# A change to a kernel

A Trainium2 kernel in raw Bass for eight cores. Each change is traced through the code before it is run; then its result is given, and at the end why.

## The inputs

The reference program's inputs, by name, type and shape, before any split over the cores:

~~~text
x: float32 [2, 128, 256]
ctx_1024: float32 [2, 2048, 128]
L0_xattn_Wq: float32 [256, 2048]
L0_xattn_Wk: float32 [128, 2048]
L0_xattn_Wv: float32 [128, 2048]
L0_xattn_Wo: float32 [2048, 256]
L0_xattn_gq: float32 [128]
L0_xattn_gk: float32 [128]
L0_attn_w_in: float32 [256, 768]
L0_attn_b_in: float32 [768]
L0_attn_w_out: float32 [256, 256]
L0_attn_b_out: float32 [256]
L0_ffn_w1: float32 [1024, 256]
L0_ffn_b1: float32 [1024]
L0_ffn_ln_g: float32 [1024]
L0_ffn_ln_b: float32 [1024]
L0_ffn_w2: float32 [256, 1024]
L0_ffn_b2: float32 [256]
L1_xattn_Wq: float32 [256, 256]
L1_xattn_bq: float32 [256]
L1_xattn_Wk: float32 [128, 256]
L1_xattn_bk: float32 [256]
L1_xattn_Wv: float32 [128, 256]
L1_xattn_bv: float32 [256]
L1_xattn_Wkv_dca: float32 [128, 512]
L1_xattn_bkv_dca: float32 [512]
L1_xattn_qn_w: float32 [16]
L1_xattn_qn_b: float32 [16]
L1_xattn_kn_w: float32 [16]
L1_xattn_kn_b: float32 [16]
L1_xattn_kn_dca_w: float32 [16]
L1_xattn_kn_dca_b: float32 [16]
L1_xattn_Wo: float32 [256, 256]
L1_xattn_bo: float32 [256]
L1_attn_qkv: float32 [256, 768]
L1_attn_o_proj: float32 [256, 256]
L1_attn_gamma: float32 [256]
L1_attn_beta: float32 [256]
L1_ffn_router_w: float32 [16, 256]
L1_ffn_expert_bias: float32 [16]
L1_ffn_gate_proj: float32 [16, 256, 224]
L1_ffn_up_proj: float32 [16, 256, 224]
L1_ffn_down_proj: float32 [16, 224, 256]
~~~

## The kernel

This version passes the check below. Parts that the changes do not touch are left out, as marked.

~~~python
from contextlib import ExitStack
import numpy as np
import concourse.bass as bass
from concourse import mybir
F32 = mybir.dt.float32
F32R = mybir.dt.float32r
BF16 = mybir.dt.bfloat16
ALU = mybir.AluOpType
ACT = mybir.ActivationFunctionType
AX = mybir.AxisListType
P = 128
EPS = 1e-5
def build(nc, a, out):
    B, S, D = a["x"].shape
    KV = a["ctx_1024"].shape[1]
    C = a["ctx_1024"].shape[2]
    H = 16
    HD0 = a["L0_xattn_gq"].shape[0]
    NC = KV // P
    KC = D // P
# ... lines 21 to 25 left out
    with ctx:
# ... lines 27 to 30 left out
        ps = ctx.enter_context(nc.psum_tensor("ps", [P, 8, 512], F32))
# ... lines 32 to 89 left out
        HD = D // H
        QUAD_ROWS = 32
# ... lines 92 to 106 left out
        SA_VW = HD + 2
# ... lines 108 to 153 left out
        TILE = P // HD
        KBLOCKS = H // TILE * NC // 4
        TBLOCKS = NC // 4
# ... lines 157 to 173 left out
        xb_khi = [at("xb_khi0", 64 * KB, [P, NC * P], F32R), at("xb_khi1", 32 * KB, [P, NC * P], F32R)]
        xb_k = [at("xb_k0", 72 * KB, [P, NC * P]), at("xb_k1", 112 * KB, [P, NC * P])]
        xb_klo = [at("xb_klo0", 72 * KB, [P, NC * P], F32R), at("xb_klo1", 112 * KB, [P, NC * P], F32R)]
# ... lines 177 to 180 left out
        xb_gain = sb("xb_gain", [P, 2, HD])
# ... lines 182 to 189 left out
        xb_qhi = at("xb_qhi", 80 * KB, [P, 2, 2, S], F32R)
        xb_qlo = at("xb_qlo", 82 * KB, [P, 2, 2, S], F32R)
        pair_mask = sb("pair_mask", [P, 2])
        xb_q = at("xb_q", 104 * KB, [P, D])
        xb_t = at("xb_t", 105 * KB, [P, D])
        xb_qk = at("xb_qk", 106 * KB, [P, D])
# ... lines 196 to 207 left out
        xb_s32 = sb("xb_s32", [P, 4, KC * H])
        xb_d32 = at("xb_d32", 102.5 * KB, [P, 4, H])
        xb_den = sb("xb_den", [P, H])
        def quarter(ap, r):
            return ap.rearrange("p (g r n) -> p g r n", r=4, n=P)[:, :, r, :]
        def v_heads(c):
            return xb_v[:, c:c + 2, HD - 1:HD - 1 + H * VW].rearrange("p c (h d) -> p c h d", d=VW)[:, :, :, 0:HD]
        def heads(ap):
            return ap.rearrange("p (h d) -> p h d", d=HD)
        SCORE_BANKS = (4, 6, 2)
# ... lines 218 to 262 left out
        semaphores = {
            "x_loaded": "DMA: x",
            "ctx_loaded": "DMA: the context's first four chunks",
            "ctx_rest_loaded": "DMA: its other chunks",
            "wk_loaded": "DMA: Wk of the first quarter of the heads",
            "wk2_loaded": "DMA: Wk of the second quarter",
            "wq_loaded": "DMA: Wq of the first half of the heads",
            "wq2_loaded": "DMA: Wq of the second half",
            "small_loaded": "DMA: the causal mask in the order of this core's rows, the gains of q and k",
            "wvo_loaded": "DMA: Wv and Wo",
            "out_done": "DMA: the output is in DRAM",
            "const_made": "Pool: constants",
            "ident_ready": "Pool: the identity",
            "pool_chain": "Pool: its own last result",
            "dve_chain": "DVE: its own last result; the first is the operand of products that nobody reads",
# ... lines 278 to 280 left out
            "xT_psum": "TensorE: the normalised stream transposed, in bank 5 at first, then in bank 0",
            "xnT_ready": "ACT: it in SBUF",
            "x_updated": "DVE: a block added to a sequence of the stream",
            "y_psum": "TensorE: what a block adds to a sequence",
            "ctxT_psum": "TensorE: four context chunks transposed",
            "ctxT_hi_done": "ACT: their high part",
            "ctxT_lo_done": "DVE: their low part, the bank is read",
            "wk_split": "DVE: four heads of Wk, then of Wo in high and low parts",
            "wkT_psum": "TensorE: four heads of Wk transposed",
            "wkT_done": "ACT: them in SBUF",
            "q_psum": "TensorE: a group of q",
            "q_squared": "ACT: the high part of four heads of Wk, then the squares of a group of q",
            "q_ss_done": "DVE: their sums, q_sq is read",
            "q_rstd_done": "Pool: 1/RMS of a group of q",
            "qn_done": "DVE: the group over its RMS, the bank is read",
            "qT_psum": "TensorE: two heads of q transposed",
            "qT_done": "ACT: them in SBUF with the gains",
            "gains_done": "DVE: the gains' product, their largest, the shift of the scores",
            "q3_psum": "TensorE: two heads of q3",
            "q3_hi_done": "ACT: their high part",
            "q3_lo_done": "DVE: the low part of q3, then of the values, the bank is read",
            "k_psum": "TensorE: a group of k",
            "k_squared": "ACT: its squares, the bank is read",
            "k_ss_done": "DVE: their sums, half of sq is read",
# ... lines 305 to 307 left out
            "p_done": "ACT: their exponentials, s_sb is read",
            "pv_chunk": "TensorE: a step's sums, p_sb is read",
            "o_done": "DVE: a group of heads divided by its sums, the banks are read",
# ... lines 311 to 313 left out
            "aT_done": "ACT: their high part",
            "sa_w_loaded": "DMA: Wk of the other heads, then the self attention's weights",
            "mask_ready": "Pool: the masks",
            "sa_q_psum": "TensorE: half of k, then of q, transposed",
            "sa_qkT": "ACT: a half of q with its bias",
            "sa_v_psum": "TensorE: v",
            "sa_v_done": "ACT and DVE: v and its ones",
            "sa_km_done": "DVE: a half of k with its bias, once for each head of a pair",
            "sa_s_psum": "TensorE: four heads' scores",
            "sa_max_done": "DVE: the maxima of four heads, scaled",
            "sa_p_done": "ACT: four heads' exponentials",
            "sa_pT_psum": "TensorE: four heads of them transposed",
            "sa_pT_done": "DVE: those in SBUF, the bank is read",
            "sa_o_psum": "TensorE: all heads' sums in columns, then in rows",
            "sa_o_done": "DVE: the sums in SBUF, then divided",
# ... lines 329 to 331 left out
            "ffb_loaded": "DMA: its biases and gains",
            "wabs_done": "ACT: a weight matrix's sizes summed in each partition",
            "small_psum": "TensorE: the gains in a row, their largest everywhere, the mean sizes everywhere",
            "wq_quant": "DVE: the scales, then each third of a matrix's rounding",
            "wqT_loaded": "DMA: the first, then the second ternary weights transposed",
            "ff_ss_done": "ACT: the squares of a half of the normed inner stream summed",
            "ff_r_done": "Pool: the factor of the layernorm and 1/RMS of its result, then the stream with the outer bias, then 1/RMS of the second quantisation's rows",
            "ff_q_done": "DVE: the stream rounded, then a half of the inner stream",
            "ff_qT_psum": "TensorE: a part of it transposed",
            "ff_qT_done": "DVE: it clipped, in bf16",
            "ff_h_psum": "TensorE: a half of the inner products",
            "ff_h_done": "DVE: a half scaled, with its bias, then a half times 1 + tanh, twice its silu",
            "ff_silu": "ACT: the tanh of half of it",
            "ff_gelu": "ACT: a half's gelu",
            "ff_lnvar": "DVE: mean and variance of the inner layernorm",
            "ff_lnrstd": "Pool: its 1/deviation",
            "ff_normed": "DVE: a half through the inner layernorm",
            "xb_wkv_loaded": "DMA: the second cross attention's weights of k and v, its gains, q's bias, k's and v's in a row, then its weights of q",
            "xb_d_loaded": "DMA: the last rows, their weights, the output's and the biases of k and v everywhere",
            "xb_w_split": "DVE: the weights of k (centred) and v in high and low parts, then k's bias centred",
            "xb_q_ready": "DVE: q's gains times k's and the shift of the scores, then Wq and bq centred",
            "xb_bk_psum": "TensorE: k's bias in a column",
            "xb_bk_done": "ACT: it in SBUF, the bank is read",
            "xb_k_psum": "TensorE: a block of centred k, transposed",
            "xb_k_sq": "ACT: its squares",
            "xb_k_kept": "ACT: the block with its bias in SBUF, its bank is read",
            "xb_k_var": "TensorE: the means of four blocks' squares over the heads, a block in each quadrant",
            "xb_k_dev": "ACT: the deviations of four blocks, the bank is read",
            "xb_k_rstd": "DVE: their reciprocals, then the low part of them with a block's in its own columns",
            "xb_rk_done": "ACT: a block's reciprocals in its own columns, then the high part of all four",
            "xb_k_spread": "TensorE: four blocks' reciprocals at a quarter of their keys, in all rows of the heads",
            "xb_k_norm": "DVE: those quarters of the blocks times them, the bank is read",
            "xb_k_high": "ACT, for the last four DVE: their high part",
            "xb_k_low": "Pool, for the last four DVE: their low part, in place of the blocks",
            "xb_v_psum": "TensorE: two chunks of v",
# ... lines 367 to 373 stand in the diff
            "xb_qk_done": "DVE: q times k's gains",
            "xb_qT_psum": "TensorE: it transposed, eight heads in a bank's quarter",
            "xb_qT_high": "DVE: eight heads' high part, even and odd heads apart",
            "xb_qT_low": "DVE: their low part",
            "xb_s_psum": "TensorE: four heads' scores with two chunks",
            "xb_p_done": "ACT: their exponentials, the banks are read",
            "xb_pv_done": "TensorE: their sums, xb_p is read",
            "xb_oh_done": "DVE: four heads' sums in SBUF, the bank is read",
            "xb_ohT_psum": "TensorE: them transposed",
            "xb_o_done": "DVE: four heads divided (their bank is read), or half of the heads added to the last rows' part",
            "xb_oT_psum": "TensorE: half of the heads transposed",
            "xb_oT_done": "DVE: them in SBUF",
            "xb_last_psum": "TensorE: the next step for the last rows, in the bank that holds no sums",
            "xb_last_copied": "DVE: that result (k and q one after the other) in SBUF",
            "xb_kd_ss": "DVE: the last rows' squares of k summed",
            "xb_kd_rstd": "Pool: 1/deviation of their k",
            "xb_kdm_done": "DVE: their k and v masked head by head",
            "xb_sd_centred": "DVE: their scores less the maxima, bank 0 is read",
            "xb_pd_exp": "ACT: the exponentials of those",
            "xb_pd_done": "DVE: their probabilities",
            "xb_od_done": "DVE: their part of the heads with v's bias, bank 1 is read",
            "sb_w_loaded": "DMA: the single-headed attention's weights",
            "sb_w_psum": "TensorE: Wq, Wk or Wv of it transposed, then Wq times Wk transposed, then Wv times Wo",
            "sb_w_done": "ACT: that in SBUF, its bank is read",
            "sb_vo_done": "DVE: the single head\'s product of v and o in SBUF",
            "sb_rstd_done": "Pool: the factor of its two norms",
            "sb_psum": "TensorE: its next product",
            "sb_act": "ACT: its next result",
            "sb_dve": "DVE: its next result",
# ... lines 403 to 405 left out
            "mo_psum": "TensorE: the router transposed, then its scores",
            "mo_act": "ACT: the router's weights, the normalised rows transposed, then its exponentials",
            "mo_centred": "DVE: the router's scores less their maxima",
# ... lines 409 to 411 left out
            "mo_silu": "ACT: silu of its gates",
            "mo_a_done": "DVE: times its ups and the experts' weights",
            "mo_aT_psum": "TensorE: that transposed",
            "mo_aT_done": "ACT: it in SBUF, the bank is read",
            "mo_down_psum": "TensorE: a group through its downs, mo_aT's half is read; the last one: the sums of all quadrants' experts",
            "mo_y_done": "DVE: those in SBUF, then the rows with the quadrants' sum added",
        }
        M = {name: sem(name) for name in semaphores}
        block = ctx.enter_context(nc.Block())
        @block.sync
        def _(sp):
            def load_context(first, last, loaded):
                sp.dma_start(ctx_nat[:, first:last, 0:C],
                             a["ctx_1024"][0].rearrange("(p c) d -> p c d", c=NC)[:, first:last, :]).then_inc(M[loaded], 16)
# ... lines 426 to 459 left out
            for j in range(KC):
                for q in range(P // QUAD_ROWS):
                    first = q % 2 * 2 * QUAD_ROWS + j * QUAD_ROWS
                    sp.dma_start(w_out[first:first + QUAD_ROWS, q // 2, :],
                                 a["L0_attn_w_out"][j * P + q * QUAD_ROWS:j * P + (q + 1) * QUAD_ROWS, :]).then_inc(M["sa_w_loaded"], 16)
# ... lines 465 to 486 left out
            def down_weights(first, last):
                for e in range(first, last, 2):
# ... lines 489 to 503 left out
            sp.wait_ge(M["xb_k_psum"], KBLOCKS)
# ... lines 505 to 512 left out
            sp.wait_ge(M["sb_w_psum"], 1)
# ... lines 514 to 516 left out
            sp.wait_ge(M["sb_w_psum"], 5)
# ... lines 518 to 526 left out
        def _(pool):
            links = [0]
            def chained(ins):
                links[0] += 1
                ins.then_inc(M["pool_chain"], 1)
                pool.wait_ge(M["pool_chain"], links[0])
# ... lines 533 to 572 left out
            for g in range(TBLOCKS):
                rows = head_rows[g * QUAD_ROWS:(g + 1) * QUAD_ROWS, :]
# ... lines 575 to 591 left out
            def k_low(b):
                r = b % 4
                pool.wait_ge(M["xb_k_high"], b + 1)
                pool.tensor_tensor(quarter(xb_klo[b // 4][:, :], r), quarter(xb_k[b // 4][:, :], r), quarter(xb_khi[b // 4][:, :], r).bitcast(F32), ALU.subtract).then_inc(M["xb_k_low"], 1)
# ... lines 596 to 623 left out
        def _(act):
            def xnT_copy(k):
                act.wait_ge(M["xT_psum"], k + 1)
                act.activation(xnT[:, :, :], ps[:, (5, 0, 6)[k], 0:KC * B * S].rearrange("p (k s) -> p k s", k=KC), ACT.Copy).then_inc(M["xnT_ready"], 1)
            def context_high(j):
                act.wait_ge(M["ctxT_psum"], j + 1)
                act.activation(ctxT_hi[:, 4 * j:4 * j + 4, :], ps[:, CTX_BANKS[j], :], ACT.Copy).then_inc(M["ctxT_hi_done"], 1)
            def query_part(c):
# ... lines 632 to 638 left out
                elif c < 6:
                    for j in (2 * (c - 4), 2 * (c - 4) + 1):
                        act.wait_ge(M["wkT_psum"], j + 1)
                        act.activation(wkT[:, G * j:G * j + G, :], ps[:, 4 + j, :], ACT.Copy).then_inc(M["wkT_done"], 1)
                elif c < 8:
                    if c == 6:
                        act.wait_ge(M["gains_done"], 1)
                    for j in (2 * (c - 6), 2 * (c - 6) + 1):
                        act.wait_ge(M["qT_psum"], j + 1)
                        act.activation(qT[:, G * j:G * j + G, :], ps[:, 4 + j % 2, :], ACT.Copy, scale=gqk[:, 0:1]).then_inc(M["qT_done"], 1)
                elif c < 12:
# ... lines 650 to 653 left out
                    act.activation(q3_hi[:, 0, G * j:G * j + G, :], ps[:, 6 + j % 2, :].rearrange("p (h s) -> p h s", h=G),
                                   ACT.Copy).then_inc(M["q3_hi_done"], 1)
            def weight_sizes(j):
# ... lines 657 to 662 left out
                i, r = j // SIZE_PARTS, slice(j % SIZE_PARTS * n, (j % SIZE_PARTS + 1) * n)
                act.activation(w_sizes[:, :], (w1, w2)[i][:, :, :].rearrange("p k n -> p (k n)")[:, r], ACT.Abs,
                               accum_out=w_abs[:, j:j + 1]).then_inc(M["wabs_done"], 1)
            def weights_high(g):
                r = slice(g * 512, (g + 1) * 512)
                act.wait_ge(M[("wk_loaded", "wk2_loaded", "sa_w_loaded", "sa_w_loaded")[g]], 16)
                act.activation(wk_hi[:, r], wk[:, r], ACT.Copy).then_inc(M["q_squared"], 1)
# ... lines 670 to 693 left out
            for j, kind in O_STEPS:
                if kind == "oT":
                    act.wait_ge(M["oT_psum"], j + 1)
                    act.activation(oT[:, G * j:G * j + G, :], ps[:, j % 2, :], ACT.Copy).then_inc(M["oT_done"], 1)
                elif kind == "aT":
                    act.wait_ge(M["aT_psum"], j + 1)
                    act.activation(aT_hi[:, G * j:G * j + G, :], ps[:, 2 + j % 2, :], ACT.Copy).then_inc(M["aT_done"], 1)
            def k_squares(b):
                act.wait_ge(M["xb_k_kept"], b + 1)
                act.activation(xb_sq[b // 4][:, b % 4, :], xb_k[b // 4][:, b % 4 * 512:b % 4 * 512 + 512], ACT.Square).then_inc(M["xb_k_sq"], 1)
            def k_keep(b):
                act.wait_ge(M["xb_k_psum"], b + 1)
                act.activation(xb_k[b // 4][:, b % 4 * 512:b % 4 * 512 + 512], ps[:, K_BANKS[b], :], ACT.Identity,
# ... lines 707 to 712 left out
            def k_columns(t):
                act.wait_ge(M["xb_k_rstd"], 2 * t + 1)
                for g in range(TBLOCKS):
                    act.activation(xb_rk[:, g, :], xb_dev[:, :], ACT.Copy, scale=quad_mask[:, g:g + 1]).then_inc(M["xb_rk_done"], 1)
                act.wait_ge(M["xb_rk_done"], 5 * t + TBLOCKS)
                if t > 0:
                    act.wait_ge(M["xb_k_spread"], TBLOCKS)
                act.activation(xb_rk_hi[:, :, :], xb_rk[:, :, :], ACT.Copy).then_inc(M["xb_rk_done"], 1)
            def k_high(b):
                act.wait_ge(M["xb_k_norm"], b + 1)
                act.activation(quarter(xb_khi[b // 4][:, :], b % 4), quarter(xb_k[b // 4][:, :], b % 4), ACT.Copy).then_inc(M["xb_k_high"], 1)
            def values(u):
# ... lines 725 to 727 left out
                act.activation(v_heads(2 * u), ps[:, u % 2, :].rearrange("p (c h d) -> p c h d", c=2, d=HD), ACT.Copy).then_inc(M["xb_v_done"], 1)
            def single_head_copy(n):
                act.wait_ge(M["sb_w_psum"], n + 1)
                act.activation((sb_wT + [sb_qk])[n][:, :, :], ps[:, SB_BANKS[n], :].rearrange("p (k d) -> p k d", k=KC), ACT.Copy).then_inc(M["sb_w_done"], 1)
            act.wait_ge(M["xb_bk_psum"], 1)
            act.activation(xb_bkT[:, :], ps[:, 5, 0:2], ACT.Copy).then_inc(M["xb_bk_done"], 1)
            act.wait_ge(M["xb_bk_done"], 1)
            for b in range(TBLOCKS):
# ... lines 736 to 745 left out
            for q in range(4):
# ... lines 747 to 751 left out
                if q == 0:
                    act.wait_ge(M["sa_v_psum"], 1)
                    act.activation(sa_v[:, 0:H * SA_VW].rearrange("p (h d) -> p h d", d=SA_VW)[:, :, 0:HD], ps[:, 1, 0:D].rearrange("p (h d) -> p h d", h=H), ACT.Copy).then_inc(M["sa_v_done"], 1)
# ... lines 755 to 760 left out
            act.activation(sa_oT[:, :, :], ps[:, 5, 0:D].rearrange("p (k s) -> p k s", k=KC), ACT.Copy).then_inc(M["sa_oT_done"], 1)
            k_keep(7)
            for b in range(TBLOCKS, KBLOCKS):
# ... lines 764 to 769 left out
            halves = [slice(t * HALF, (t + 1) * HALF) for t in range(2)]
# ... lines 771 to 783 left out
            values(5)
            k_columns(1)
            values(6)
            values(7)
            act.activation(xb_den[:, 0:1], eps2[:, 0:1], ACT.Sqrt)
            k_high(2)
            single_head_copy(1)
            k_high(3)
            single_head_copy(2)
# ... lines 793 to 798 stand in the diff
            single_head_copy(3)
            act.wait_ge(M["xb_q_ready"], 1)
            for m in range(0, UNITS, 2):
                act.wait_ge(M["xb_s_psum"], m // 2 + 1)
                if m // 2 >= PBUFS:
                    act.wait_ge(M["xb_pv_done"], m // 2 - PBUFS + 1)
                bank = SCORE_BANKS[m // 2 % 3]
                act.activation(xb_p[m // 2 % PBUFS][:, :, :], ps[:, bank:bank + 2, :], ACT.Exp, bias=xb_shift[:, 0:1]).then_inc(M["xb_p_done"], 1)
# ... lines 807 to 810 left out
            act.activation(mo_rT[:, :, :], ps[:, 2, 0:KC * E].rearrange("p (k e) -> p k e", k=KC), ACT.Copy).then_inc(M["mo_act"], 1)
            act.wait_ge(M["sb_psum"], 1)
            act.activation(sb_hT[:, :, :], ps[:, 0, 0:KC * S].rearrange("p (k s) -> p k s", k=KC), ACT.Copy).then_inc(M["sb_act"], 1)
            act.wait_ge(M["sb_psum"], 2)
            act.activation(sb_gT[:, :], ps[:, 1, 0:KC * R], ACT.Copy).then_inc(M["sb_act"], 1)
# ... lines 816 to 818 left out
            act.activation(sb_pT[:, :], ps[:, 5, 0:R], ACT.Copy).then_inc(M["sb_act"], 1)
            act.wait_ge(M["sb_psum"], 5)
            act.activation(sb_oT[:, :, :], ps[:, 6, 0:KC * R].rearrange("p (k r) -> p k r", k=KC), ACT.Copy).then_inc(M["sb_act"], 1)
            act.wait_ge(M["xT_psum"], 4)
            act.activation(mo_xnT[:, :, :], ps[:, 0, 0:KC * R].rearrange("p (k r) -> p k r", k=KC), ACT.Copy).then_inc(M["mo_act"], 1)
# ... lines 824 to 828 left out
            def product_copy(k):
# ... lines 830 to 832 left out
                act.activation(mo_aT[:, k % 2, :, :], ps[0:IP, 1 - k % 2, 0:IC * P].rearrange("p (i n) -> p i n", i=IC), ACT.Copy).then_inc(M["mo_aT_done"], 1)
# ... lines 834 to 840 left out
        def _(dve):
            links = [0]
            def chained(ins):
                links[0] += 1
                ins.then_inc(M["dve_chain"], 1)
                dve.wait_ge(M["dve_chain"], links[0])
            def layernorm(k, rstd_count, rows=P, meanwhile=None):
                for b in range(B):
                    if k > 0:
                        dve.wait_ge(M["x_updated"], B * k + b)
                    chained(dve.bn_stats(stats[0:rows, b, :], x_sb[0:rows, b, :]))
                    dve.bn_aggr(meanvar[0:rows, b, :], stats[0:rows, b, :]).then_inc(M["ln_var"], 1)
# ... lines 853 to 857 left out
                for b in range(B):
                    if rstd_count:
                        ins = dve.tensor_scalar(xn[0:rows, b, :], x_sb[0:rows, b, :], meanvar[0:rows, b, 0:1], rstd[0:rows, b:b + 1], ALU.subtract, ALU.mult)
                    else:
                        ins = dve.tensor_scalar(xn[0:rows, b, :], x_sb[0:rows, b, :], meanvar[0:rows, b, 0:1], None, ALU.subtract)
                    ins.then_inc(M["xn_ready"], 1)
            chained(dve.memset(warm[:, :], 1.0))
            def context_low(j):
                dve.wait_ge(M["ctxT_hi_done"], j + 1)
                dve.tensor_tensor(ctxT_lo[:, 4 * j:4 * j + 4, :], ps[:, CTX_BANKS[j], :].rearrange("p (c k) -> p c k", c=4),
                                  ctxT_hi[:, 4 * j:4 * j + 4, :].bitcast(F32), ALU.subtract).then_inc(M["ctxT_lo_done"], 1)
            def query_part(c):
# ... lines 870 to 879 left out
                elif 8 <= c < 12:
                    j = c - 8
                    dve.wait_ge(M["q3_hi_done"], j + 1)
                    dve.tensor_tensor(q3_lo[:, 0, G * j:G * j + G, :], ps[:, 6 + j % 2, :].rearrange("p (h s) -> p h s", h=G),
                                      q3_hi[:, 0, G * j:G * j + G, :].bitcast(F32), ALU.subtract).then_inc(M["q3_lo_done"], 1)
# ... lines 885 to 892 left out
            def split_weights(g):
                r = slice(g * 512, (g + 1) * 512)
                dve.wait_ge(M["q_squared"], g + 1)
                dve.tensor_tensor(wk_lo[:, r], wk[:, r], wk_hi[:, r].bitcast(F32), ALU.subtract).then_inc(M["wk_split"], 1)
# ... lines 897 to 953 left out
            def split_output_weights(g):
# ... lines 955 to 957 left out
                dve.tensor_tensor(wo_lo[:, r, :], wo[:, r, :], wo_hi[:, r, :].bitcast(F32), ALU.subtract).then_inc(M["wk_split"], 1)
            def values_low(j):
                dve.wait_ge(M["aT_done"], j + 1)
                dve.tensor_tensor(aT_lo[:, G * j:G * j + G, :], ps[:, 2 + j % 2, :].rearrange("p (h s) -> p h s", h=G),
                                  aT_hi[:, G * j:G * j + G, :].bitcast(F32), ALU.subtract).then_inc(M["q3_lo_done"], 1)
            def per_head(ap, n):
                return ap.unsqueeze(2).to_broadcast([ap.shape[0], n, HD])
# ... lines 965 to 967 left out
            def preparation(step):
# ... lines 969 to 977 left out
                elif step == 3:
                    dve.tensor_tensor(by_head[1], wkv, by_head[0].bitcast(F32), ALU.subtract).then_inc(M["xb_w_split"], 1)
                elif step == 4:
# ... lines 981 to 983 left out
                    chained(dve.tensor_reduce(xb_bound[:, 0:1], xb_gain[:, 0, :], AX.X, ALU.max, apply_absolute_value=True))
                    chained(dve.tensor_reduce(xb_bound[:, 1:2], xb_gain[:, 1, :], AX.X, ALU.add, apply_absolute_value=True))
# ... lines 986 to 988 left out
                elif step == 7:
                    dve.wait_ge(M["xb_wkv_loaded"], 12 * 16)
                    head_means(xb_s32[:, 2, 0:KC * H], xb_wq[:, :, :].rearrange("p k (h d) -> p (k h) d", d=HD), KC * H)
                    head_means(xb_s32[:, 3, 0:H], heads(xb_bq[:, :]), H)
                elif step == 8:
                    for w, means, n in ((xb_wq[:, :, :].rearrange("p k (h d) -> p (k h) d", d=HD), xb_s32[:, 2, 0:KC * H], KC * H),
                                        (heads(xb_bq[:, :]), xb_s32[:, 3, 0:H], H)):
                        dve.tensor_tensor(w, w, per_head(means, n), ALU.subtract).then_inc(M["xb_q_ready"], 1)
            def key_bias():
                bk = xb_bk_row[:, :].rearrange("p (h v d) -> p h v d", v=2, d=HD)[:, :, 0, :]
                head_means(xb_s32[0:1, 0, 0:H], bk, H)
                dve.tensor_tensor(heads(xb_bk_centred[:, :]), bk, per_head(xb_s32[0:1, 0, 0:H], H), ALU.subtract).then_inc(M["xb_w_split"], 1)
# ... lines 1001 to 1003 left out
            def k_reciprocals_low(t):
                dve.wait_ge(M["xb_rk_done"], 5 * (t + 1))
                if t > 0:
                    dve.wait_ge(M["xb_k_spread"], TBLOCKS)
                dve.tensor_tensor(xb_rk_lo[:, :, :], xb_rk[:, :, :], xb_rk_hi[:, :, :].bitcast(F32), ALU.subtract).then_inc(M["xb_k_rstd"], 1)
            def k_normalise(b):
                k = quarter(xb_k[b // 4][:, :], b % 4)
                dve.wait_ge(M["xb_k_spread"], b + 1)
                dve.tensor_tensor(k, k, ps[:, RK_BANKS[b], :].rearrange("p (g n) -> p g n", n=P), ALU.mult).then_inc(M["xb_k_norm"], 1)
# ... lines 1013 to 1045 left out
            for q in range(4):
                r = slice(4 * q, 4 * q + 4)
# ... lines 1048 to 1057 left out
            o = ps[:, 7, :].rearrange("p (h d) -> p h d", d=QUAD_ROWS)
# ... lines 1059 to 1062 left out
            k_normalise(0)
# ... lines 1064 to 1078 left out
            def clipped(part, dst, src):
                dve.wait_ge(M["ff_qT_psum"], part)
# ... lines 1081 to 1083 left out
            halves = [slice(t * HALF, (t + 1) * HALF) for t in range(2)]
            quantise(0, xn, ff_q1, [slice(0, D)], lambda: k_normalise(1))
# ... lines 1086 to 1102 left out
            for r in halves:
                chained(dve.scalar_tensor_tensor(out=ff_h2[:, 0, r], in0=ff_h[:, 0, r], scalar=ff_mv[:, 0, 0:1], in1=lng_all[:, r], op0=ALU.subtract, op1=ALU.mult))
# ... lines 1105 to 1108 left out
            quantise(1, ff_h2, ff_h, halves, lambda: k_normalise(2))
            k_reciprocals_low(1)
            for g in range(2):
                clipped(2 + g, ff_qT2[:, 4 * g:4 * g + 4, :], ps[:, 4 + g, :].rearrange("p (i s) -> p i s", s=S))
            scale_back(1)
            k_normalise(3)
            dve.wait_ge(M["y_psum"], 3)
            dve.scalar_tensor_tensor(out=x_sb[:, 0, :], in0=ps[:, 1, 0:D], scalar=ff_dq[:, 1, :], in1=x_sb[:, 0, :],
# ... lines 1117 to 1130 stand in the diff
                dve.tensor_tensor(xb_qhi[:, t, :, :], q.unsqueeze(1).to_broadcast([P, 2, S]), pair_mask[:, :].unsqueeze(2).to_broadcast([P, 2, S]),
                                  ALU.mult).then_inc(M["xb_qT_high"], 1)
                dve.wait_ge(M["xb_qT_high"], t + 1)
                for i in range(2):
                    last = dve.scalar_tensor_tensor(out=xb_qlo[:, t, i, :], in0=q, scalar=pair_mask[:, i:i + 1], in1=xb_qhi[:, t, i, :].bitcast(F32),
                                                    op0=ALU.mult, op1=ALU.subtract)
                last.then_inc(M["xb_qT_low"], 1)
            dve.wait_ge(M["xb_qT_psum"], 1)
            queries(0)
            dve.wait_ge(M["sb_w_psum"], 5)
            dve.tensor_copy(sb_vo[:, :, :], ps[:, SB_BANKS[4], :].rearrange("p (k d) -> p k d", k=KC)).then_inc(M["sb_vo_done"], 1)
            k_normalise(7)
            queries(1)
            def late_key_parts():
                for b in range(TBLOCKS, KBLOCKS):
                    dve.wait_ge(M["xb_k_norm"], b + 1)
                    dve.tensor_copy(quarter(xb_khi[1][:, :], b % 4), quarter(xb_k[1][:, :], b % 4)).then_inc(M["xb_k_high"], 1)
                for b in range(TBLOCKS, KBLOCKS):
                    k = quarter(xb_k[1][:, :], b % 4)
# ... lines 1150 to 1155 stand in the diff
            def last_rows(stage):
                if stage == 0:
                    dve.wait_ge(M["xb_last_psum"], 1)
                    dve.tensor_copy(xb_ydT[:, :, :], ps[:, 1, 0:DCA].unsqueeze(1).to_broadcast([P, 8, DCA])).then_inc(M["xb_last_copied"], 1)
                elif stage == 1:
                    dve.wait_ge(M["xb_last_psum"], 2)
                    chained(dve.tensor_tensor(xb_kd[:, :], ps[:, 1, :], xb_bd[:, :], ALU.add))
                    k, k2 = xb_kd[:, 0:D], xb_qk[:, :]
                    head_means(xb_d32[:, 0, :], heads(k), H)
                    chained(dve.tensor_tensor(heads(k), heads(k), per_head(xb_d32[:, 0, :], H), ALU.subtract))
                    chained(dve.tensor_tensor(k2, k, k, ALU.mult))
                    dve.tensor_reduce(xb_d32[:, 1, :], heads(k2), AX.X, ALU.add).then_inc(M["xb_kd_ss"], 1)
                elif stage == 5:
                    dve.wait_ge(M["xb_kd_rstd"], 1)
                    k = heads(xb_kd[:, 0:D])
                    chained(dve.tensor_tensor(k, k, per_head(xb_d32[:, 3, :], H), ALU.mult))
                    chained(dve.tensor_tensor(k, k, vec(xb_vec, 4), ALU.mult))
                    chained(dve.tensor_tensor(k, k, vec(xb_vec, 5), ALU.add))
# ... lines 1174 to 1179 left out
                elif stage == 8:
# ... lines 1181 to 1183 left out
                    dve.tensor_tensor(pd, sd, per_head(xb_d32[:, 0, :], H), ALU.subtract).then_inc(M["xb_sd_centred"], 1)
                elif stage == 10:
# ... lines 1186 to 1188 left out
                    dve.tensor_tensor(pd, pd, per_head(xb_d32[:, 2, :], H), ALU.mult).then_inc(M["xb_pd_done"], 1)
# ... lines 1190 to 1200 left out
            def outputs(n):
                dve.wait_ge(M["xb_ohT_psum"], n // 2 + 1)
                o = ps[:, n // 2, n % 2 * S:(n % 2 + 1) * S].rearrange("p (h d) -> p h d", h=QUAD)
                chained(dve.reciprocal(xb_den[:, n * QUAD:(n + 1) * QUAD], o[:, :, 2 * HD - 1]))
                dve.tensor_tensor(heads(xb_t[:, n * QUAD * HD:(n + 1) * QUAD * HD]), o[:, :, HD - 1:2 * HD - 1],
                                  per_head(xb_den[:, n * QUAD:(n + 1) * QUAD], QUAD), ALU.mult).then_inc(M["xb_o_done"], 1)
            def joined(kc):
                r = slice(kc * P, (kc + 1) * P)
                dve.wait_ge(M["xb_od_done"], 1)
                dve.wait_ge(M["xb_o_done"], (2, 5)[kc])
# ... lines 1211 to 1220 stand in the diff
            outputs(0)
            outputs(1)
            for stage in (10, 11, 12):
                last_rows(stage)
            joined(0)
            sums_copy(1)
            outputs(2)
            outputs(3)
# ... lines 1229 to 1232 left out
            def single_head_input():
                dve.wait_ge(M["ln_var"], 5 * B)
                dve.wait_ge(M["sb_w_loaded"], 64)
                chained(dve.scalar_tensor_tensor(out=sb_h[:, :], in0=x_sb[:, 0, :], scalar=meanvar[:, 0, 0:1], in1=sb_g[:, 0, :], op0=ALU.subtract, op1=ALU.mult))
# ... lines 1237 to 1255 left out
            dve.tensor_scalar(mo_s[:, :], mo_s[:, :], mo_m[:, 0:1], None, ALU.subtract).then_inc(M["mo_centred"], 1)
# ... lines 1257 to 1282 left out
        def _(pe):
            def hold_clock(bank, n):
                for _ in range(n):
                    pe.matmul(ps[:, bank, :], ident16, ident16.unsqueeze(1).to_broadcast([P, 4, P]), start=True, stop=True)
# ... lines 1287 to 1347 left out
            def warm_up(n, bank=7):
                for _ in range(n):
                    pe.matmul(ps[:, bank, :], warm[:, :], warm[:, :].unsqueeze(1).to_broadcast([P, 4, P]), start=True, stop=True)
            def scores(i):
# ... lines 1352 to 1361 left out
                for t in range(2):
                    c = b * NC + 2 * c2 + t
                    bank = score_bank(i) + t
# ... lines 1365 to 1401 left out
            def weighted_sums(i):
# ... lines 1403 to 1409 left out
                for t in range(2):
                    c = b * NC + 2 * c2 + t
                    for h in range(G):
                        at = ps[:, 4 + 2 * (j % 2) + h // 2, (h % 2) * (C + 2):(h % 2) * (C + 2) + C + 1]
                        first = c2 == 0 and t == 0
# ... lines 1415 to 1458 left out
            def k_block(b):
# ... lines 1460 to 1467 left out
                t, c = slice(b // 4 * P, (b // 4 + 1) * P), slice(b % 4 * 4, b % 4 * 4 + 4)
# ... lines 1469 to 1472 left out
            def k_variances(t):
                pe.wait_ge(M["xb_k_sq"], TBLOCKS * (t + 1))
# ... lines 1475 to 1478 left out
                for r in range(4):
                    for g in range(TBLOCKS):
                        last = pe.matmul(ps[g * QUAD_ROWS:(g + 1) * QUAD_ROWS, VAR_BANKS[t], 0:P], head_mean[:, r, :], xb_sq[t][:, g, r * P:(r + 1) * P],
                                         start=(r == 0), stop=(r == 3), skip_group_check=True)
                last.then_inc(M["xb_k_var"], 1)
            def k_spread(b):
                pe.wait_ge(M["mask_ready"], 3)
                pe.wait_ge(M["xb_k_rstd"], 2 * (b // 4 + 1))
                if b == 0:
                    pe.wait_ge(M["xb_k_kept"], 6)
                elif b == 1:
                    pe.wait_ge(M["sa_o_done"], 2)
                elif b == 2:
                    pe.wait_ge(M["x_updated"], 2)
                elif b == 3:
                    pe.wait_ge(M["xb_k_kept"], 5)
                elif b < 6:
                    pe.wait_ge(M["ff_qT_done"], 3)
                elif b == 6:
                    pe.wait_ge(M["xb_k_norm"], TBLOCKS + 1)
                else:
                    pe.wait_ge(M["xb_v_done"], VBLOCKS)
                for part in (xb_rk_hi, xb_rk_lo):
                    last = pe.matmul(ps[:, RK_BANKS[b], :], head_spread[:, b % 4 * P:(b % 4 + 1) * P], part[:, :, :],
                                     start=(part is xb_rk_hi), stop=(part is xb_rk_lo))
                last.then_inc(M["xb_k_spread"], 1)
# ... lines 1505 to 1517 left out
            for b in range(TBLOCKS):
# ... lines 1519 to 1522 left out
            for q in range(4):
                pe.matmul(ps[:, 4 + q, :], ident16, causal16.unsqueeze(1).to_broadcast([P, 4, S]), start=True, stop=False, skip_group_check=True)
# ... lines 1525 to 1532 left out
            for j in range(KC):
                pe.wait_ge(M["sa_qkT"], j + 1)
                pe.wait_ge(M["sa_km_done"], j + 1)
                for q in range(4):
                    rows = slice(q * QUAD_ROWS, (q + 1) * QUAD_ROWS)
                    last = pe.matmul(ps[:, 4 + q, j * 2 * S:(j + 1) * 2 * S], sa_qT[rows, j, :], sa_km[rows, j, :, :], start=False, stop=(j == KC - 1), skip_group_check=True)
# ... lines 1539 to 1544 left out
            for g in range(4):
# ... lines 1546 to 1549 left out
                if g < 3:
                    k_block(TBLOCKS + g)
            pe.wait_ge(M["sa_v_done"], 3)
            for g in range(4):
                pe.wait_ge(M["sa_pT_done"], g + 1)
                for t in range(4):
                    first = (8 * (t // 2) + 2 * g + t % 2) * SA_VW
                    last = pe.matmul(ps[t * QUAD_ROWS:(t + 1) * QUAD_ROWS, 4, g * S:(g + 1) * S], sa_v[:, first:first + QUAD_ROWS], sa_pT[:, 0, 4 * g + t, :],
                                     start=True, stop=True, skip_group_check=True)
# ... lines 1559 to 1570 left out
            k_spread(0)
# ... lines 1572 to 1575 left out
            for b in range(1, TBLOCKS):
                k_spread(b)
# ... lines 1578 to 1580 left out
            pe.wait_ge(M["xb_k_kept"], KBLOCKS)
# ... lines 1582 to 1591 left out
                                     start=(kc == 0), stop=(kc == KC - 1))
                last.then_inc(M["ff_h_psum"], 1)
            def single_head_transpose(n):
                if n == 0:
                    pe.wait_ge(M["sb_w_loaded"], 32)
                else:
                    pe.wait_ge(M["sb_w_done"], n)
                for j in range(KC):
# ... lines 1600 to 1612 stand in the diff
                    single_head_transpose(0)
            single_head_transpose(1)
            pe.wait_ge(M["ff_h_done"], 2)
            warm_up(3, 4)
            for g in range(2):
                pe.wait_ge(M["ff_q_done"], 2 + g)
                for t in range(4):
                    last = pe.transpose(ps[:, 4 + g, t * P:(t + 1) * P], ff_h[:, 0, (4 * g + t) * P:(4 * g + t + 1) * P], ident[:, :])
                last.then_inc(M["ff_qT_psum"], 1)
            pe.wait_ge(M["xb_v_done"], VBLOCKS)
            pe.wait_ge(M["wqT_loaded"], 32)
            for ic in range(FC):
                if ic % 4 == 0:
                    pe.wait_ge(M["ff_qT_done"], 2 + ic // 4)
                last = pe.matmul(ps[:, 1, 0:D], ff_qT2[:, ic, :], w2qT[:, :, ic, :], start=(ic == 0), stop=(ic == FC - 1))
            last.then_inc(M["y_psum"], 1)
            k_spread(4)
# ... lines 1630 to 1647 stand in the diff
                last = pe.transpose(ps[:, 1, t * S:(t + 1) * S], xb_qk[:, t * P:(t + 1) * P], ident[:, :])
            last.then_inc(M["xb_qT_psum"], 1)
            def scores_t(b):
                t, first = b // (NC // 2), b % (NC // 2) * 2
                if b == 0:
                    pe.wait_ge(M["xb_k_high"], TBLOCKS)
                    pe.wait_ge(M["xb_k_low"], TBLOCKS)
                    pe.wait_ge(M["sb_w_done"], 4)
                    pe.wait_ge(M["xb_k_norm"], KBLOCKS - 1)
                    pe.wait_ge(M["xb_qT_high"], 1)
                if b == 1:
                    pe.wait_ge(M["sb_vo_done"], 1)
                if b == NC // 2:
# ... lines 1661 to 1679 stand in the diff
                    pe.wait_ge(M["xb_const"], 2)
                    pe.wait_ge(M["xb_k_norm"], KBLOCKS)
                elif first == 0:
                    pe.wait_ge(M["xb_sd_centred"], 1)
                def chunk(i, c):
                    for q in range(QUAD):
                        h = (2 * t + i) * QUAD + q
                        last = pe.matmul(ps[32 * q:32 * q + 32, t, i * S:(i + 1) * S], xb_v[0:P - 1, c, h * VW:h * VW + 2 * HD],
                                         xb_p[(2 * b + i) % PBUFS][0:P - 1, q // 2, (c % 2 * 2 + q % 2) * S:(c % 2 * 2 + q % 2 + 1) * S],
                                         start=(c == 0 and i == 0), stop=(c == NC - 1), skip_group_check=True)
                    if c == first + 1:
                        last.then_inc(M["xb_pv_done"], 1)
                if first == 0:
                    pe.wait_ge(M["xb_p_done"], 2 * b + 2)
# ... lines 1694 to 1696 left out
                else:
                    for i in range(2):
                        pe.wait_ge(M["xb_p_done"], 2 * b + 1 + i)
                        chunk(i, first)
                        chunk(i, first + 1)
            def last_rows(stage):
                if stage == 0:
                    pe.wait_ge(M["xb_d_loaded"], 7 * 16)
                    pe.wait_ge(M["xb_qT_low"], 2)
# ... lines 1706 to 1709 left out
                elif stage == 6:
# ... lines 1711 to 1714 left out
                    for kc in range(KC):
                        last = pe.transpose(ps[:, 1, D + kc * S:D + (kc + 1) * S], xb_q[:, kc * P:(kc + 1) * P], ident[:, :])
# ... lines 1717 to 1743 left out
            for first in range(0, UNITS, BATCH):
                scores_t(first // BATCH)
                if first in LAST_BATCHES:
                    last_rows(LAST_BATCHES[first])
                elif first == HALF_UNITS + 2 * BATCH:
                    sums_transpose(0)
                elif first == UNITS - 2 * BATCH:
                    output_transpose(0)
                if first > 0:
                    head_sums(first // BATCH - 1)
# ... lines 1754 to 1804 left out
            def gates_and_ups(k):
                for t, w in ((0, mo_gate[k]), (1, mo_up[k])):
                    for kc in range(KC):
                        for q in range(QUADS):
                            last = pe.matmul(ps[q * R:(q + 1) * R, 3 + k, t * EI:(t + 1) * EI], mo_xnT[:, kc, :], w[:, q, kc, :],
                                             start=(kc == 0), stop=(kc == KC - 1), skip_group_check=True)
# ... lines 1811 to 1842 left out
def kernel(**inputs):
# ... lines 1844 to 1847 left out
    B, S, D = x.shape
    share = CORES // B
    rows = S // share
    nc = bacc.Bacc("TRN2", target_bir_lowering=False, num_devices=CORES)
    in_maps = []
    for core in range(CORES):
        b, first = core // share, core % share * rows
# ... lines 1855 to 1865 left out
~~~

## The check

Each version is built for the chip and then run in the instruction-level simulator with its race detector on. The run must end, and the outputs must be finite and agree with the reference within bounds. A version can fail by a data race, a semaphore race, a deadlock, NaN or inf, wrong values, a read of memory that it has not written, or a refusal by the build. The simulator fills memory that was never written with NaN and refuses most reads of bytes that still belong to an earlier tile.

## Change 1, to the kernel above

~~~diff
--- before.py
+++ after.py
@@ -367,7 +367,7 @@
             "xb_v_done": "ACT: them in SBUF, the bank is read",
             "xb_const": "Pool: the constants around v, then the order of the experts",
             "xb_q_psum": "TensorE: q, centred",
-            "xb_q_sq": "ACT: its squares",
+            "xb_q_sq": "ACT: its squares, then itself as it is",
             "xb_q_ss": "DVE: their sums",
             "xb_q_sqrt": "ACT: the deviations",
             "xb_q_done": "DVE: q with its gains, for the last rows",
@@ -793,6 +793,7 @@
             xnT_copy(2)
             act.wait_ge(M["xb_q_psum"], 1)
             act.activation(xb_t[:, :], ps[:, 1, 0:D], ACT.Square).then_inc(M["xb_q_sq"], 1)
+            act.activation(xb_q[:, :], ps[:, 1, 0:D], ACT.Copy).then_inc(M["xb_q_sq"], 1)
             act.wait_ge(M["xb_q_ss"], 1)
             act.activation(xb_s32[:, 2, 0:H], xb_s32[:, 1, 0:H], ACT.Sqrt, scale=1.0 / HD, bias=eps2[:, 0:1]).then_inc(M["xb_q_sqrt"], 1)
             act.activation(xb_den[:, 0:1], eps2[:, 0:1], ACT.Exp)
@@ -1117,14 +1118,17 @@
                                      op0=ALU.mult, op1=ALU.add).then_inc(M["x_updated"], 1)
             layernorm(3, 3, meanwhile=lambda: k_normalise(4))
             k_normalise(5)
+            k_normalise(6)
             vec = lambda t, j, n=H: t[:, j, :].unsqueeze(1).to_broadcast([P, n, HD])
             dve.wait_ge(M["xb_q_sq"], 1)
             dve.tensor_reduce(xb_s32[:, 1, 0:H], heads(xb_t[:, :]), AX.X, ALU.add).then_inc(M["xb_q_ss"], 1)
-            k_normalise(6)
+            dve.wait_ge(M["xb_q_ss"], 1)
+            dve.wait_ge(M["xb_q_sq"], 2)
+            chained(dve.tensor_tensor(heads(xb_t[:, :]), heads(xb_q[:, :]), vec(xb_gain, 0), ALU.mult))
             dve.wait_ge(M["xb_q_sqrt"], 1)
             chained(dve.reciprocal(xb_s32[:, 3, 0:H], xb_s32[:, 2, 0:H]))
-            chained(dve.tensor_tensor(heads(xb_q[:, :]), heads(ps[:, 1, 0:D]), per_head(xb_s32[:, 3, 0:H], H), ALU.mult))
-            chained(dve.tensor_tensor(heads(xb_qk[:, :]), heads(xb_q[:, :]), vec(xb_gain, 0), ALU.mult))
+            dve.wait_ge(M["sb_w_psum"], 4)
+            chained(dve.tensor_tensor(heads(xb_qk[:, :]), heads(xb_t[:, :]), per_head(xb_s32[:, 3, 0:H], H), ALU.mult))
             dve.tensor_tensor(heads(xb_qk[:, :]), heads(xb_qk[:, :]), vec(xb_gain, 1), ALU.add).then_inc(M["xb_qk_done"], 1)
             def queries(t):
                 q = ps[:, 1, t * S:(t + 1) * S]
@@ -1150,6 +1154,7 @@
                     dve.wait_ge(M["xb_k_high"], b + 1)
                     dve.tensor_tensor(quarter(xb_klo[1][:, :], b % 4), k, quarter(xb_khi[1][:, :], b % 4).bitcast(F32), ALU.subtract).then_inc(M["xb_k_low"], 1)
             def query_gains():
+                chained(dve.tensor_tensor(heads(xb_q[:, :]), heads(xb_q[:, :]), per_head(xb_s32[:, 3, 0:H], H), ALU.mult))
                 chained(dve.tensor_tensor(heads(xb_q[:, :]), heads(xb_q[:, :]), vec(xb_vec, 0), ALU.mult))
                 dve.tensor_tensor(heads(xb_q[:, :]), heads(xb_q[:, :]), vec(xb_vec, 1), ALU.add).then_inc(M["xb_q_done"], 1)
             pd = heads(xb_pd[:, :])
@@ -1211,10 +1216,10 @@
                 dve.tensor_tensor(xb_o[:, r], xb_o[:, r], xb_t[:, r], ALU.add).then_inc(M["xb_o_done"], 1)
                 dve.wait_ge(M["xb_oT_psum"], kc + 1)
                 dve.tensor_copy(xb_qfT[:, kc, :], ps[:, kc, kc * S:(kc + 1) * S]).then_inc(M["xb_oT_done"], 1)
+            late_key_parts()
             last_rows(0)
+            query_gains()
             last_rows(1)
-            late_key_parts()
-            query_gains()
             for stage in (5, 6, 8):
                 last_rows(stage)
             sums_copy(0)
@@ -1600,13 +1605,14 @@
                     for kc in range(KC):
                         last = pe.transpose(ps[:, SB_BANKS[n], j * D + kc * P:j * D + (kc + 1) * P], sb_w[:, kc, n * D + j * P:n * D + (j + 1) * P], ident[:, :])
                 last.then_inc(M["sb_w_psum"], 1)
-            def single_head_product(n):
+            def single_head_product(n, blocks=(0, 1)):
                 pe.wait_ge(M["sb_w_done"], 2 + n)
                 left, right = ((sb_wT[0], sb_wT[1]), (sb_wT[2], sb_wo))[n]
-                for i in range(KC):
+                for i in blocks:
                     for j in range(KC):
                         last = pe.matmul(ps[:, SB_BANKS[3 + n], i * D:(i + 1) * D], left[:, j, i * P:(i + 1) * P], right[:, j, :], start=(j == 0), stop=(j == KC - 1))
-                last.then_inc(M["sb_w_psum"], 1)
+                if KC - 1 in blocks:
+                    last.then_inc(M["sb_w_psum"], 1)
             for u in range(2, VBLOCKS):
                 v_block(u)
                 if u == 3:
@@ -1630,18 +1636,19 @@
             k_spread(5)
             single_head_transpose(2)
             pe.wait_ge(M["xb_k_norm"], 2)
-            single_head_product(0)
+            single_head_product(0, (0,))
             pe.wait_ge(M["x_updated"], 3)
             pe.wait_ge(M["xb_q_ready"], 3)
             pe.matmul(ps[:, 1, 0:D], ones[0:1, :], xb_bq[0:1, :], start=True, stop=False)
             pe.wait_ge(M["xb_k_norm"], 3)
             xn_transposes(3)
+            k_spread(6)
             pe.wait_ge(M["xnT_ready"], 3)
             for kc in range(KC):
                 last = pe.matmul(ps[:, 1, 0:D], xnT[:, kc, :], xb_wq[:, kc, :], start=False, stop=(kc == KC - 1))
             last.then_inc(M["xb_q_psum"], 1)
-            k_spread(6)
             k_spread(7)
+            single_head_product(0, (1,))
             single_head_product(1)
             pe.wait_ge(M["xb_qk_done"], 1)
             for t in range(2):
@@ -1661,19 +1668,26 @@
                     pe.wait_ge(M["xb_k_high"], KBLOCKS)
                     pe.wait_ge(M["xb_k_low"], KBLOCKS)
                     pe.wait_ge(M["xb_qT_low"], 2)
-                if b >= 1:
+                if b > 1:
                     pe.wait_ge(M["xb_p_done"], 2 * b - 1)
-                for c in (first, first + 1):
-                    for k, q in ((xb_khi, xb_qhi), (xb_klo, xb_qhi), (xb_khi, xb_qlo)):
-                        if b == 0 and c == 0 and q is xb_qlo:
-                            pe.wait_ge(M["xb_qT_low"], 1)
-                        for j in range(4):
-                            rows = slice(j * QUAD_ROWS, (j + 1) * QUAD_ROWS)
-                            bank = SCORE_BANKS[(2 * b + j // 2) % 3] + j % 2
-                            last = pe.matmul(ps[:, bank, c % 2 * 2 * S:(c % 2 + 1) * 2 * S], k[t][rows, c * P:(c + 1) * P], q[rows, t, :, :],
-                                             start=(k is xb_khi and q is xb_qhi), stop=(q is xb_qlo), skip_group_check=True)
-                            if c == first + 1 and q is xb_qlo and j % 2 == 1:
-                                last.then_inc(M["xb_s_psum"], 1)
+                def part(groups):
+                    for c in (first, first + 1):
+                        for k, q in ((xb_khi, xb_qhi), (xb_klo, xb_qhi), (xb_khi, xb_qlo)):
+                            if b == 0 and c == 0 and q is xb_qlo:
+                                pe.wait_ge(M["xb_qT_low"], 1)
+                            for j in groups:
+                                rows = slice(j * QUAD_ROWS, (j + 1) * QUAD_ROWS)
+                                bank = SCORE_BANKS[(2 * b + j // 2) % 3] + j % 2
+                                last = pe.matmul(ps[:, bank, c % 2 * 2 * S:(c % 2 + 1) * 2 * S], k[t][rows, c * P:(c + 1) * P], q[rows, t, :, :],
+                                                 start=(k is xb_khi and q is xb_qhi), stop=(q is xb_qlo), skip_group_check=True)
+                                if c == first + 1 and q is xb_qlo and j % 2 == 1:
+                                    last.then_inc(M["xb_s_psum"], 1)
+                if b == 1:
+                    part((0, 1))
+                    pe.wait_ge(M["xb_p_done"], 1)
+                    part((2, 3))
+                else:
+                    part((0, 1, 2, 3))
             def head_sums(b):
                 t, first = b // (NC // 2), b % (NC // 2) * 2
                 if b == 0:
~~~

### Trace

1. The hunks in order:
 - The `xb_q_sq` comment now covers two increments.
 - ACT adds a copy of bank 1 (256 columns) into `xb_q`.
 - DVE moves `k_normalise(6)` up, builds `xb_t` from `xb_q`, adds waits on `xb_q_ss`, `xb_q_sq` 2 and `sb_w_psum` 4, and stops reading bank 1.
 - `query_gains` gains a multiply by `xb_s32[:, 3, 0:H]`.
 - `late_key_parts` moves before `last_rows(0)`, and `query_gains` before `last_rows(1)`.
 - `single_head_product` is split into blocks.
 - PE moves `k_spread(6)` up and block 1 of product 0 after `k_spread(7)`.
 - `scores_t(1)` runs groups 0, 1 before its `xb_p_done` wait.

2. Sizes. `KC` is 2 with D = 256 and H = 16, so HD = 16 and TILE = 8. The 8 KB spacing of the key tiles gives NC = 16, TBLOCKS = 4 and KBLOCKS = 8. `xb_q`, `xb_t` and `xb_qk` hold 1 KB per partition at 104, 105 and 106 KB. They are adjacent and do not overlap.

3. Can PE overwrite bank 1 while ACT's second read runs? ACT reads it for Square (`xb_q_sq` 1) and Copy (`xb_q_sq` 2). The next PE writer is the query transposes, behind `pe.wait_ge(M["xb_qk_done"], 1)`. DVE reaches that increment only after `dve.wait_ge(M["xb_q_sq"], 2)`. The chain closes it. DVE no longer reads bank 1 here, so no ACT/DVE bank conflict arises. Both ACT operands are fp32, a legal PSUM read and SBUF write.

4. Up to its overwrite, `xb_t` has three uses: ACT's squares, DVE's reduce, DVE's overwrite. The reduce waits `xb_q_sq` 1, and the overwrite follows `dve.wait_ge(M["xb_q_ss"], 1)`, so the reduce has completed. The product of `xb_q` and the gain waits for value 2. The Trainium skill warns that the DVE drain does not make same-engine read-after-write safe; `chained` supplies the semaphore for `xb_t`, the reciprocal and `xb_qk`. Algebraically (q·gain)·rstd equals (q·rstd)·gain, so only rounding changes.

5. Does normalised `xb_q` still arrive for the last rows? `query_gains` multiplies by the reciprocal in row 3 of `xb_s32`, then by `xb_vec` 0, and adds `xb_vec` 1. The first two are chained. The printed stage between writes `xb_ydT`, not `xb_s32`. PE's stage 0 waits `xb_d_loaded` at 112, and DVE's `last_rows(0)` waits `xb_last_psum` 1. `query_gains` stays behind it. The scratch use of `xb_qk` in `last_rows(1)` comes after `xb_qT_psum`, so the transposes have read it.

6. PE order and deadlock. `k_spread(6)` waits `xb_k_norm` 5, made by `k_normalise(4)` within layernorm 3. Its own operand wait, `xb_k_rstd` 4, was already met by block 4. DVE's `k_normalise(6)` needs `xb_k_spread` 7, now issued before the q products, so waiting for it before `xb_q_sq` makes no cycle. Besides the waits already met by block 4, `k_spread(7)` waits for the values. DVE's wait for `sb_w_psum` 4 needs block 1 of product 0, issued before PE waits on `xb_qk_done`. No cycle appears.

7. Split product. Block 0 writes columns 0–255 of `SB_BANKS[3]`, block 1 columns 256–511. Block 1's `start` clears written-bits of the bank, not data, and block 0 is already summed; block 0 survives. `KC - 1 in blocks` is false for (0,) and true for (1,) and (0, 1), so the count still goes 4 then 5. The q accumulation in bank 1 is interrupted by `k_spread(6)`, whose bank awaits block 4's reading and is not used by q. `SB_BANKS`, `RK_BANKS` and the placement of `sb_wT` are left out; the new `sb_w_psum` 4 wait guards `xb_qk` against the delayed product. Whether `xb_q` or `xb_t` meets those bytes cannot be settled from the print.

8. `scores_t(1)`: unit 2 (groups 0, 1) uses banks 2, 3; unit 3 (groups 2, 3) wraps to banks 4, 5. Unit 0 read banks 4, 5, so `xb_p_done` 1 is needed only by unit 3, and it stands before `part((2, 3))`. Banks 2, 3 have no earlier score unit; `sb_w_done` 4, `xb_k_norm` 7 and `sb_vo_done` cover their other readers. At b = 2 the wait is 3, covering units 1 and 2. At the last b the code is as before. `xb_s_psum` rises at j = 1 then j = 3, two per b, in ACT's order. Groups in one part write different banks, so row tiles do not collide.

9. `late_key_parts` earlier: is the count of `xb_k_high` mixed? ACT adds 1–4, the fourth in `k_high(3)` before its Square. DVE waited on `xb_q_sq`, so its additions 5–8 come after. PE's wait for 4 has one meaning.

10. `xb_k_low` has Pool's four, then DVE's four. Formerly `last_rows(0)` stood before DVE's, behind `xb_last_psum` 1, which followed PE's wait for `xb_k_low` 4. That order is gone. Could DVE's fifth addition come before Pool's fourth, so PE's wait for 4 is met early? DVE has waited for layernorm 3, whose factor comes through `rstd`; if Pool makes it after `k_low(3)`, the order is kept. Pool's calls are in left-out lines, so no finding can be based on them. By dependency, `k_low(3)` becomes ready after `k_normalise(3)`, which DVE issues before the stream update that feeds layernorm 3; it tends to come first.

11. Do the earlier writes to `xb_khi1` (32 KB) meet an old reader? `queries(0)` waits `xb_qT_psum`, so all PE work before it is complete; block 7 waits `xb_k_norm` 8. In-place low parts wait for their high parts.

12. Weighing: the riskiest new access is DVE's early `xb_k_low` increment; the printed candidate for closing it is layernorm 3's wait on Pool's factor, and its Pool order is unseen. The bank 1 copy is closed by `xb_q_sq` 2, and the score banks by `xb_p_done` 1. With no fault shown, a pass is forecast, a semaphore race being the main alternative.

Verdict before the run: it passes the check (chance of passing: 60 in 100).

### Result

The version failed with a semaphore race.

~~~text
SemaphoreRace: DVE (I-1730) increments semaphore 201:xb_k_low from 4 to 5 and is not ordered after PE (I-3241)'s wait for it >= 4, which can be met by Pool (I-487) (incremented it to 4) and also by this update: on hardware the wait may pass after either.
~~~

## Trying a fix

Step 10 named this fault: with `late_key_parts` moved ahead of `last_rows(0)`, DVE's fifth `xb_k_low` (I-1730) follows neither PE's wait for 4 (I-3241) nor Pool's fourth (I-487). DVE must wait for that fourth; `xb_k_high` is already ordered by `xb_q_sq`.

~~~diff
--- before.py
+++ after.py
@@ -1150,4 +1150,5 @@
                     dve.wait_ge(M["xb_k_norm"], b + 1)
                     dve.tensor_copy(quarter(xb_khi[1][:, :], b % 4), quarter(xb_k[1][:, :], b % 4)).then_inc(M["xb_k_high"], 1)
+                dve.wait_ge(M["xb_k_low"], TBLOCKS)
                 for b in range(TBLOCKS, KBLOCKS):
                     k = quarter(xb_k[1][:, :], b % 4)
~~~

Only Pool can raise `xb_k_low` to 4, since DVE's own updates follow the new wait. They are then ordered after every increment that PE's wait counted. Pool's fourth needs `xb_k_high` 4, which ACT gives before `xb_q_sq`, so a deadlock is unlikely; Pool's order of calls is left out. The main risk is a second fault hidden by this one, such as the early `xb_q` against the delayed product's operands. Chance of passing: 84 in 100.

The patched version passed the check.

The run confirms that ordering DVE's additions behind Pool's fourth satisfies the check, deadlock included; the patched version was not run on a chip. The patch cures the fault and keeps the early call; DVE's low parts, and all that DVE does after them, now come after Pool's fourth `k_low`. "DVE's fifth `xb_k_low`" is wrong: I-1730 is DVE's first addition, "from 4 to 5". No other printed place needs mending.

## Why change 1 failed

For a wait for at least a count, an increment that it did not count is safe when ordered after the wait, or after the increments that the wait counted. The message says that the first order is missing; the patched version's pass shows that the second is enough. Before the change the first held: `dve.wait_ge(M["xb_last_psum"], 1)` is met only by PE's last-rows work, issued after `scores_t(0)`.

On a chip, three Pool additions and one from DVE would also make 4, and PE could reach chunk 3 of `xb_klo0`, in `scores_t(1)`, while `k_low(3)` is still writing it in place. No printed line orders DVE behind Pool's fourth, so this harm is possible; it is inferred, not run.

The trace in hindsight. Step 10 reached the place, saw that "That order is gone" and asked a fair question: "Could DVE's fifth addition come before Pool's fourth". The addition it calls DVE's fifth is DVE's first, the fifth of the count. An edge there would have been enough, as the patched version shows. The step then settled on "it tends to come first", which is timing, not order, and no printed edge stood behind it.

Step 9 had such an edge: `xb_q_sq` places DVE's additions to `xb_k_high` after ACT's four, which suffices. Step 10 needed the same for `xb_k_low`. Step 12 called layernorm 3's wait on Pool's factor "the printed candidate", although that wait is itself in left-out lines, as is the Pool order that the step admits is unseen. An order that cannot be named is an open fault, and a wait for Pool's fourth was a line that could be written.

To carry over. When increments of a shared semaphore are moved earlier on one engine, find each lower-valued wait on it elsewhere and name the edge that holds the moved increments until that wait has passed, or show that the intended increments already precede them.
